# A change to a kernel

A Trainium2 kernel in raw Bass. Each change is traced through the code before it is run; then its result is given, and at the end why.

## The inputs

From the reference program:

~~~python
kernel_name = 'mk_perceiver_d2_seqx_r2_5acb4f'
~~~

The reference program's inputs, by name, type and shape:

~~~text
x: float32 [32, 32, 512]
ctx_1024: float32 [32, 257, 512]
L0_xattn_Wq: float32 [512, 512]
L0_xattn_bq: float32 [512]
L0_xattn_Wk: float32 [512, 512]
L0_xattn_bk: float32 [512]
L0_xattn_Wv: float32 [512, 512]
L0_xattn_bv: float32 [512]
L0_xattn_Wo: float32 [512, 512]
L0_xattn_bo: float32 [512]
L0_attn_Wq: float32 [512, 512]
L0_attn_Wk: float32 [512, 512]
L0_attn_Wv: float32 [512, 512]
L0_attn_gate_w: float32 [512, 512]
L0_attn_gate_b: float32 [512]
L0_attn_p_w: float32 [512, 512]
L0_attn_p_b: float32 [512]
L0_attn_out_w: float32 [512, 512]
L0_attn_out_b: float32 [512]
L0_attn_clock_w: float32 [512, 16]
L0_attn_clock_b: float32 [16]
L0_attn_ln1_g: float32 [512]
L0_attn_ln1_b: float32 [512]
L0_attn_ln2_g: float32 [512]
L0_attn_ln2_b: float32 [512]
L0_attn_mlp_w1: float32 [512, 2048]
L0_attn_mlp_b1: float32 [2048]
L0_attn_mlp_w2: float32 [2048, 512]
L0_attn_mlp_b2: float32 [512]
L0_ffn_Wg: float32 [512, 2048]
L0_ffn_bg: float32 [2048]
L0_ffn_Wu: float32 [512, 2048]
L0_ffn_bu: float32 [2048]
L0_ffn_Wd: float32 [2048, 512]
L0_ffn_bd: float32 [512]
L0_ffn_Wq: float32 [512, 512]
L0_ffn_keys: float32 [4, 64, 2, 64]
L0_ffn_down_embed: float32 [2048, 512]
L0_ffn_up_embed: float32 [2048, 512]
L1_xattn_ln_g: float32 [512]
L1_xattn_ln_b: float32 [512]
L1_xattn_Wq: float32 [512, 1024]
L1_xattn_Wkv: float32 [512, 2048]
L1_xattn_Wm: float32 [512, 1024]
L1_xattn_Wo: float32 [1024, 512]
L1_xattn_bo: float32 [512]
L1_attn_A: float32 [128]
L1_attn_Wb: float32 [512, 128]
L1_attn_bb: float32 [128]
L1_attn_Wc: float32 [128, 512]
L1_attn_bc: float32 [512]
L1_attn_Wd: float32 [512, 512]
L1_attn_bd: float32 [512]
L1_attn_Wdelta: float32 [512, 128]
L1_attn_bdelta: float32 [128]
L1_ffn_fast_b: float32 [16, 16]
L1_ffn_w_fc: float32 [2048, 512]
L1_ffn_w_proj: float32 [512, 2048]
L1_ffn_u: float32 [2048, 16]
L1_ffn_v: float32 [16, 512]
L1_ffn_gate: float32 []
~~~

## The kernel

This version passes the check below. Parts that the changes do not touch are left out, as marked.

~~~python
import numpy as np
import concourse.bass as bass
from concourse import mybir
from contextlib import ExitStack
B, L, D = 32, 32, 512
N = B * L
M = 257
KT_ = D // 128
TT = N // 128
C2 = N // 512
F = 2048
NQ = F // 512
TOPK = int(2 * np.log(L))
NKEYS, NEXP, PH = 64, 2048, 4
HD1, H1 = 64, 16
INNER = HD1 * H1
# ... lines 17 to 19 left out
PAIRS = B // 2
GROUPS = [(w, half) for w in ("dk", "dv", "dq") for half in range(2)]
# ... lines 22 to 58 left out
TABLE_AT, at = {}, 0
# ... lines 60 to 68 left out
COLUMN_AT, at = {}, 0
# ... lines 70 to 73 left out
def perceiver(nc, dram, out):
# ... lines 75 to 80 left out
    with ctx:
        def sb(name, shape, dt=f32):
            return ctx.enter_context(nc.sbuf_tensor(name, shape, dt))
        def sem(name):
            return ctx.enter_context(nc.semaphore(name))
        consts = sb("consts", [128, TABLE_COLS])
        cols = sb("cols", [128, COLUMN_COLS])
        def tab(name, rows=128):
            a, n = TABLE_AT[name]
            return consts[0:rows, a:a + n]
# ... lines 91 to 95 left out
        moments = sb("moments", [128, 96])
        scales = sb("scales", [128, 80])
        f32r = mybir.dt.float32r
        last_high, last_low = sb("last_high", [128, 4, 32], f32r), sb("last_low", [128, 4, 32], f32r)
        last_raw = tab("rot").rearrange("p (k b) -> p k b", k=4)
        with ExitStack() as until_last:
# ... lines 102 to 107 stand in the diff
                return until_last.enter_context(nc.sbuf_tensor(name, shape, f32))
            Y = shared("Y", [128, 4, N])
            XN = shared("XN", [128, 4, N])
            H = shared("H", [128, 2, 4, N])
            arena = shared("arena", [128, 6, 4, 512])
            RN = 18048
            R = shared("R", [128, RN])
        def over(n):
            until_last.enter_context(nc.sbuf_tensor(f"skip{len(skips)}", [128, n], f32))
            skips.append(n)
        skips = []
        with ExitStack() as until_last:
            def part(name, shape):
                return until_last.enter_context(nc.sbuf_tensor(name, shape, f32r))
            y_low = part("y_low", [128, 4, N])
            y_high = part("y_high", [128, 4, N])
# ... lines 124 to 128 left out
        with ExitStack() as until_last:
            def shared_r(name, shape):
                return until_last.enter_context(nc.sbuf_tensor(name, shape, f32r))
# ... lines 132 to 152 left out
        with ExitStack() as until_last:
            def rounded_part(name, shape):
                return until_last.enter_context(nc.sbuf_tensor(name, shape, f32r))
# ... lines 156 to 163 left out
        with ExitStack() as until_last:
            def small_ints(name, shape):
                return until_last.enter_context(nc.sbuf_tensor(name, shape, mybir.dt.bfloat16))
# ... lines 167 to 171 left out
        with ExitStack() as until_last:
            over(28672 + 4608)
            count_tab = small_ints("count_tab", [128, TT, NQ * 4 * PH * 2])
            over(1024)
            rank_tab = small_ints("rank_tab", [128, TT, PH * NKEYS * 2])
# ... lines 177 to 182 left out
        def region(spec, base=R, limit=RN):
            got, at = {}, 0
            for name, shape in spec:
                n = int(np.prod(shape))
                ap = base[:, at:at + n]
                if len(shape) == 2:
                    ap = ap.rearrange("p (a b) -> p a b", a=shape[0])
                elif len(shape) == 3:
                    ap = ap.rearrange("p (a b c) -> p a b c", a=shape[0], b=shape[1])
                got[name] = ap
                at += n
            assert at <= limit, (at, limit)
            return got
        banks = [ctx.enter_context(nc.psum_tensor(f"bank{i}", [128, 512], f32)) for i in range(8)]
        act_bank_full, act_bank_free = sem("act_bank_full"), sem("act_bank_free")
        dve_bank_full, dve_bank_free = sem("dve_bank_full"), sem("dve_bank_free")
# ... lines 199 to 204 left out
        values_turned, values_full = sem("values_turned"), sem("values_full")
# ... lines 206 to 212 left out
        a_std, a_var = sem("a_std"), sem("a_var")
        cx_ready, top_ready, topexp_ready = sem("cx_ready"), sem("top_ready"), sem("topexp_ready")
        w_ready, w_stored, m_loaded, mt_ready, m_zero = (sem("w_ready"), sem("w_stored"), sem("m_loaded"),
                                                         sem("mt_ready"), sem("m_zero"))
        n_var, n_std = sem("n_var"), sem("n_std")
# ... lines 218 to 224 stand in the diff
            "e_a", "e_sp", "e_cum", "e_exp", "e_hh", "e_wd", "e_wdb", "f_abs", "f_rs", "f_round", "f_tern",
            "f_vhi", "f_vlo", "f_yhi", "f_hi", "f_q", "f_lo", "f_zhi", "n_plain")}
        class Units:
            def __init__(self, banks):
                self.banks, self.at, self.n = banks, {}, 0
# ... lines 230 to 234 left out
        UA, UV = Units(banks[0:4]), Units(banks[4:8])
        loads, slot_of, load_no, uses = [], {}, {}, [0] * 6
# ... lines 237 to 246 left out
        def rows4(w, r0=0, c0=0, nc_=512):
            return dram[w][r0:r0 + 512, c0:c0 + nc_].rearrange("(k p) n -> p k n", p=128)
        for n_, w in (("aq", "L0_xattn_Wq"), ("ak", "L0_xattn_Wk"), ("av", "L0_xattn_Wv"), ("ao", "L0_xattn_Wo"),
                      ("bv", "L0_attn_Wv"), ("bq", "L0_attn_Wq"), ("bk", "L0_attn_Wk"), ("bg", "L0_attn_gate_w"),
                      ("bp", "L0_attn_p_w"), ("bo", "L0_attn_out_w")):
# ... lines 252 to 284 left out
        for g_, (w, half) in enumerate(GROUPS):
            plan((w, half), rows4(PROJ[w][0], 0, PROJ[w][1] + 512 * half), g_ % 2)
        for half in range(2):
# ... lines 288 to 297 left out
        xtm, ctm = XN[:, :, :].rearrange("p a b -> p (a b)").rearrange("p (t d) -> p t d", t=8), \
            Y[:, :, :].rearrange("p a b -> p (a b)").rearrange("p (t d) -> p t d", t=8)
        ctxT32 = Y
        VA = H[:, 0].rearrange("p a b -> p (a b)").rearrange("p (t d) -> p t d", t=8)
        first_keys = R[:, 16896:17408]
        def first_high_of(i):
            return first_high[:, i] if i < 2 else late_high[:, i - 2]
        NS = region([("st", (TT, 6)), ("mv", (TT, 2)), ("std", (1, TT)), ("std1", (1, TT)), ("ratio", (1, TT)), ("warm", (1, 1))],
# ... lines 306 to 318 stand in the diff
        RD = region([("vtail", (2, 1024)), ("pt", (4, 512))], base=R2, limit=4096)
        RD["vt"] = Y[:, :, :].rearrange("p b (a n) -> p b a n", a=4)
        kts = [R[:, 5152 * i:5152 * i + 5152].rearrange("p (o i m) -> p o i m", o=8, i=2) for i in range(2)]
        last_rows = R[:, 9248:10272]
        RDm = region([("m256", (8, 32))], base=R[:, 14400:15592], limit=1192)
        RDa = region([("p", (4, 612)), ("k", (2, 8, 64))], base=arena[:, 2:4, :, :].rearrange("p s a b -> p (s a b)"), limit=4096)
        XNf = XN[:, :, :].rearrange("p a b -> p (a b)")
        RDx = region([("o", (8, CT)), ("q", (2, 8, 64)), ("ptail", (1, 512)), ("aot", (2, 256))], base=XNf, limit=4096)
# ... lines 327 to 385 left out
        def normed(eng, l, c):
            eng.wait_ge(act_bank_free, UA.at[("feat", l, c, 3)] + 1)
        def b1_order(j):
            return [(o, c) for c in range(C2) for o in range(4)] if j == 0 else [(o, c) for o in range(4) for c in range(C2)]
        def ch(c):
            return slice(512 * c, 512 * c + 512)
        def cs(cc):
            return slice(CT * cc, CT * cc + CT)
        def tl(t):
            return slice(128 * t, 128 * t + 128)
        block = ctx.enter_context(nc.Block())
        @block.tensor
        def _(pe):
            stage = [0]
            mm = nc.tensor.matmul
# ... lines 401 to 405 left out
            def open_act(key):
                u = UA.new(key)
                if u >= 4:
                    pe.wait_ge(act_bank_free, u - 3)
                return UA.banks[u % 4]
            def open_dve(key):
                u = UV.new(key)
                if u >= 4:
                    pe.wait_ge(dve_bank_free, u - 3)
                return UV.banks[u % 4]
            def on_act(key):
                pe.wait_ge(act_bank_free, UA.at[key] + 1)
# ... lines 418 to 425 left out
            def linear(bank, w, cols_, x, xc, more=False):
                for k in range(4):
                    last = mm(bank, w[:, k, cols_], x[:, k, xc], start=(k == 0), stop=(k == 3 and not more))
                return last
# ... lines 430 to 435 left out
            def features(l, c, key="feat"):
                if c:
                    on_dve(("lt", l, 7))
                else:
                    on_act(("lt", l, 3))
                for k in range(4):
                    b = open_act((key, l, c, k))
                    for i in range(4):
                        last = nc.tensor.transpose(b[:, tl(i)], LNS[l]["z"](4 * c + i)[:, tl(k)], tab("ident"))
                    last.then_inc(act_bank_full, 1)
# ... lines 446 to 460 left out
                pe.wait_ge(S["a_xn"] if t % 2 else xn_tile, t // 2 + 1)
# ... lines 462 to 599 left out
            def values(o):
                for u in range(4):
                    if u in (2, 3) and o < 2:
                        project_half("bp", o + 2, u - 2)
                    elif u in (2, 3) and o == 2:
                        first_sums(u - 2, 1, 2)
                    elif u and o == 3:
                        first_sums(u - 1, 0, 3)
                    on_act(("s", o, 3))
                    b = open_dve(("pv", o, u))
                    for t in range(2):
                        tt = 2 * u + t
                        for h in range(4):
                            for i in range(4):
                                r = slice(32 * i, 32 * i + 32)
                                last = mm(b[r, 33 * (4 * t + h):33 * (4 * t + h) + 33], RB["p"][r, h, 32 * tt:32 * tt + 32],
                                          RB["v"][r, tt, 4 * o + h, :], start=True, stop=True, tile_position=(32 * i, 32 * i))
                    last.then_inc(dve_bank_full, 1)
# ... lines 618 to 683 left out
            def split_linear(b, name, o, high, low, c, new=False):
                n = piece_no[(name, o)]
                pe.wait_ge(S["w_low"], n + 1)
                for k in range(4):
                    if new:
                        pe.wait_ge(S["x_low"], 4 * c + k + 1)
# ... lines 690 to 693 left out
            def down(name, j, ready, first, then=None):
                for c in range(C2):
                    pe.wait_ge(ready, first + 8 * j + (4 * c + 4 if (name, j) == ("b2", 0) else 7 + c))
                    for o in range(4):
                        b = open_dve((name, j, c, o))
                        split_linear(b, (name, j), o, hid_high, hid_low, c).then_inc(dve_bank_full, 1)
                        if c == C2 - 1:
                            piece_used[piece_no[((name, j), o)]] = (dve_bank_full, UV.n)
# ... lines 702 to 713 stand in the diff
            features(2, 0)
# ... lines 715 to 736 stand in the diff
                        b = open_act(("cg", j, o, c))
                        split_linear(b, ("cg", j), o, y_high, y_low, c).then_inc(act_bank_full, 1)
                        b = open_dve(("cu", j, o, c))
                        split_linear(b, ("cu", j), o, y_high, y_low, c).then_inc(dve_bank_full, 1)
                    piece_used[piece_no[(("cg", j), o)]] = (act_bank_full, UA.n)
                    piece_used[piece_no[(("cu", j), o)]] = (dve_bank_full, UV.n)
                down("cd", j, S["h_low"], 32)
            released["pieces"] = (dve_bank_full, UV.n)
            pe.wait_ge(S["c_y"], 4 * C2)
            STEPS, LEAD, LAG = TT * NQ, 3, 5
            def factors_in(n):
# ... lines 748 to 751 left out
                linear(b[:, :], W(("ce", j)), tl(t % 4), Y, ch(t // 4)).then_inc(act_bank_full, 1)
                if t == TT - 1:
                    free_after_act(("ce", j))
            def factor_rows(n):
                j, t = n // TT, n % TT
                pe.wait_ge(S["c_p"], n + 1)
# ... lines 758 to 761 left out
            def factors_out(n):
# ... lines 763 to 774 left out
                else:
                    linear(b[:, :], W(("cf", j)), tl(t % 4), SJ[j % 3], ch(t // 4)).then_inc(dve_bank_full, 1)
# ... lines 777 to 812 left out
                    last = nc.tensor.transpose(b[:, 32 * o:32 * o + 32], last_rows[0:32, tl(o)], tab("ident", 32)[:, 0:32])
                last.then_inc(act_bank_full, 1)
            def projections():
                for g_, (w, half) in enumerate(GROUPS):
# ... lines 817 to 828 left out
                    for c in range(C2):
                        if g_ == 0:
                            pe.wait_ge(S["d_xlo"], c + 1)
                        for o in range(4):
                            n = 4 * g_ + o
                            pe.wait_ge(S["d_plo"], n + 1)
                            b = open_act((w, half, o, c))
                            for k in range(4):
                                wh, wl = high[:, o, k, :], low[:, o, k, :]
                                for i, (w_, x_) in enumerate(((wh, dx_high), (wh, dx_low), (wl, dx_high))):
                                    last = mm(b[:, :], w_, x_[:, k, ch(c)], start=(k == 0 and i == 0), stop=(k == 3 and i == 2))
                            last.then_inc(act_bank_full, 1)
# ... lines 841 to 846 stand in the diff
                    two = [open_act(("sc", bb, 2 * half + par)) for par in range(2)]
                    for c in range(4):
                        for par in range(2):
                            rows = slice(64 * par, 64 * par + 64)
                            last = mm(two[par][32 * c:32 * c + 32, 0:289], RDx["q"][rows, bb // 2 % 2, 4 * half + c, tk],
                                      batch_keys(bb)[rows, 4 * half + c, :], start=True, stop=True, tile_position=(64 * par, 32 * c))
# ... lines 853 to 866 left out
                        last = nc.tensor.transpose(b[:, tl(g)], probs(bb, g, 128 * blk, 128), tab("ident"))
# ... lines 868 to 873 left out
            def weighted(bb):
# ... lines 875 to 877 left out
                def part(lhs, rhs, first, row, stop):
                    for g in range(4):
                        for c in range(4):
# ... lines 881 to 883 left out
                            else:
                                of = rhs[:, 128 * o + 64 * par:128 * o + 64 * par + 64].rearrange("p (a n) -> p a n", a=2)
                            last = mm(b[32 * c:32 * c + 32, 64 * g:64 * g + 64].rearrange("p (a n) -> p a n", a=2),
                                      lhs[:, 128 * g + 32 * c:128 * g + 32 * c + 32], of,
# ... lines 888 to 894 stand in the diff
                if i == 0:
                    pe.wait_ge(tail_full[bb // 2 % 2], 32 * (bb // 4 + 1))
                part(RDx["ptail"][64 * i:64 * i + 33, 0], RD["vtail"][64 * i:64 * i + 33, bb // 2 % 2], False, 64 * i, True
                     ).then_inc(dve_bank_full, 1)
# ... lines 899 to 921 left out
            for pr in range(PAIRS):
                b0, b1 = 2 * pr, 2 * pr + 1
                def fill(*units):
                    if pr + 1 < PAIRS:
                        memory(pr + 1, [o for o in units if pr or o not in EARLY])
                on_dve(("mem", pr, 3))
                on_act(("mem", pr, OT1 - 1))
# ... lines 929 to 939 stand in the diff
                    output(pr // (CB // 2) - 1)
                prob_blocks(b0)
                fill(4)
                prob_blocks(b1)
                fill(5)
                if pr == PAIRS - 1:
# ... lines 946 to 971 left out
            for c in range(C2):
# ... lines 973 to 976 left out
                linear(b[:, :], e_delta_b, slice(0, 128), Y, ch(c)).then_inc(act_bank_full, 1)
# ... lines 978 to 980 left out
            for c in range(C2):
                b = open_dve(("bb", c))
                linear(b[:, :], e_delta_b, slice(128, 256), Y, ch(c)).then_inc(dve_bank_full, 1)
# ... lines 984 to 989 left out
            def ed_then(b, o, c):
                mm(b[:, :], RE["wc"][:, 0, tl(o)], RE["hh"][:, 0, ch(c)], start=False, stop=True).then_inc(dve_bank_full, 1)
            four = [(i, c) for i in range(2) for c in range(C2)]
# ... lines 993 to 1075 left out
        def _(act):
            end_stage, step = common(act, act_step)
            fn = nc.scalar.activation
            def unit(key):
                u = UA.at[key]
                act.wait_ge(act_bank_full, u + 1)
                return UA.banks[u % 4]
            def copy_out(dst, src):
                fn(dst, src, ACT.Copy).then_inc(act_bank_free, 1)
# ... lines 1085 to 1099 left out
            def features(l, c, dst=None, key="feat"):
                spec = LNS[l]
                for k in range(4):
                    b = unit((key, l, c, k))
                    x = (spec["dst"] if dst is None else dst)[:, k, ch(c)]
                    if spec["g"] and dst is None:
                        fn(x, b[:, :], ACT.Identity, scale=col(spec["g"], k), bias=col(spec["b"], k)).then_inc(act_bank_free, 1)
                    else:
                        copy_out(x, b[:, :])
# ... lines 1109 to 1205 left out
            def queries_keys(o):
                for i, w in enumerate(("bq", "bk")):
                    for c in range(C2):
                        b = unit((w, o, c))
                        fn(H[:, 0, 2 + i, ch(c)], b[:, :], ACT.Square).then_inc(S["b_sq"], 1)
                        copy_out(H[:, 0, i, ch(c)], b[:, :])
            def norm_roots(o):
                fn(norms, unit(("n", o))[:, 0:128], ACT.Sqrt).then_inc(act_bank_free, 1)
# ... lines 1214 to 1253 left out
            def normed_high(c, k):
                act.wait_ge(act_bank_free, UA.at[("feat", 1, c, k)] + 1)
                fn(xn_high[:, k, ch(c)], XN[:, k, ch(c)], ACT.Copy).then_inc(S["x_high"], 1)
            def inputs(c):
                for k in range(4):
                    b = unit(("feat", 1, c, k))
                    fn(XN[:, k, ch(c)], b[:, :], ACT.Identity, scale=col(LNS[1]["g"], k), bias=col(LNS[1]["b"], k)
                       ).then_inc(act_bank_free, 1)
# ... lines 1262 to 1273 left out
            for j in range(NQ):
                for i, (o, c) in enumerate(b1_order(j)):
# ... lines 1276 to 1279 left out
                    fn(hid_raw[:, n % 2], b[:, :], ACT.Gelu, bias=col("L0_attn_mlp_b1", 4 * j + o)).then_inc(act_bank_free, 1)
                    act.wait_ge(act_bank_free, UA.at[("b1", j, o, c)] + 1)
                    fn(hid_high[:, o, ch(c)], hid_raw[:, n % 2], ACT.Copy).then_inc(S["h_high"], 1)
                    if n == 2:
                        inputs(1)
                        for m in range(4, PIECES):
# ... lines 1286 to 1308 stand in the diff
                    act.wait_ge(S["c_fac"], n + 1)
                if n >= 3:
                    act.wait_ge(S["c_mul"], n - 2)
                into = EE[n % 3].rearrange("p (x h y b) -> p x h y b", x=4, h=PH, b=2)
                for h in range(PH):
                    for x in range(4 if h == PH - 1 else 0, 8):
                        last = fn(into[:, x // 2, h, :, x % 2], RC["Ey"][:, t, h, :], ACT.Copy,
                                  scale=RC["Ex"][:, t, h, 8 * j + x:8 * j + x + 1])
                last.then_inc(S["c_ee"], 1)
            def exponentials_of(t):
                act.wait_ge(S["c_topin"], t + 1)
                fn(RT["rep"], RT["rep"], ACT.Exp)
                fn(RT["sd"], RT["sd"], ACT.Exp).then_inc(S["c_topexp"], 1)
            def hidden_high(u):
                j, o, c = u // 8, u // 2 % 4, u % 2
                vrow(("cu", j, o, c))
                fn(hid_high[:, o, ch(c)], RC["s"][:, u % 4, :], ACT.Copy).then_inc(S["h_high"], 1)
            for j in range(NQ):
                for o in range(4):
                    for c in range(C2):
# ... lines 1329 to 1334 left out
                        fn(RC["s"][:, u % 4, :], b[:, :], ACT.Silu, bias=col("L0_ffn_bg", 4 * j + o)
                           ).then_inc(act_bank_free, 1)
# ... lines 1337 to 1351 left out
            def hidden(j, t):
                b = unit(("ce", j, t))
                fn(SJ[j % 3][:, t % 4, ch(t // 4)], b[:, :], ACT.Silu).then_inc(act_bank_free, 1)
# ... lines 1355 to 1357 left out
            act.wait_ge(dve_bank_full, UV.at[("cd", 3, C2 - 1, 3)] + 1)
# ... lines 1359 to 1361 left out
            for n in range(4, TT * NQ):
# ... lines 1363 to 1367 left out
                elif j < NQ:
                    if j >= 3 and t == 0:
                        act.wait_ge(dve_bank_full, UV.at[("cf", j - 3, TT - 1)] + 1)
                    hidden(j, t)
            act.wait_ge(S["d_last"], 16)
            fn(last_high[:, :, :], last_raw, ACT.Copy).then_inc(S["d_lhi"], 1)
            act.wait_ge(dve_bank_full, UV.at[("cf", 1, TT - 1)] + 1)
            for h in range(2):
                act.wait_ge(slot_full[slot_of[("dm", h)]], 16 * load_no[("dm", h)])
                fn(wmh[:, h], W(("dm", h)), ACT.Copy).then_inc(S["d_whi"], 1)
# ... lines 1378 to 1380 left out
            fn(cth[:, :, :, :], ct_first, ACT.Copy).then_inc(S["d_chi"], 1)
# ... lines 1382 to 1447 left out
            for pr in range(PAIRS):
                b0, b1 = 2 * pr, 2 * pr + 1
# ... lines 1450 to 1538 left out
        def _(dve):
            end_stage, step = common(dve, dve_step)
            v = nc.vector
            def unit(key):
                u = UV.at[key]
                dve.wait_ge(dve_bank_full, u + 1)
                return UV.banks[u % 4]
            def on_act(key):
                dve.wait_ge(act_bank_free, UA.at[key] + 1)
# ... lines 1548 to 1765 left out
            def spread_norm(o):
                for c in range(C2):
                    for i, x in enumerate((q, k)):
                        b = unit(("n", o, i, c))
                        v.tensor_tensor(x[:, ch(c)], b[:, :], x[:, ch(c)], ALU.mult).then_inc(dve_bank_free, 1)
            def normalise(o):
                for u in range(4):
# ... lines 1773 to 1775 left out
                    v.tensor_tensor(RB["out"][:, 2 * u:2 * u + 2, :].rearrange("p t (h n) -> p (t h) n", n=32), b[:, :, 0:32],
                                    den.unsqueeze(2).to_broadcast([128, 8, 32]), ALU.mult).then_inc(dve_bank_free, 1)
# ... lines 1778 to 1797 left out
            for c in range(C2):
                for o in range(4):
# ... lines 1800 to 1802 left out
                    v.scalar_tensor_tensor(Y[:, o, ch(c)], b[:, :], col("L0_attn_out_b", o), Y[:, o, ch(c)], ALU.add, ALU.add
                                           ).then_inc(dve_bank_free, 1)
                    if (o, c) == (0, 1):
                        statistics(1, 0)
            def inputs_low(c):
                for k in range(4):
                    dve.wait_ge(S["x_high"], 4 * c + k + 1)
                    v.tensor_tensor(xn_low[:, k, ch(c)], XN[:, k, ch(c)], xn_high[:, k, ch(c)].bitcast(f32), ALU.subtract
                                    ).then_inc(S["x_low"], 1)
# ... lines 1812 to 1819 left out
            for j in range(NQ):
                for i, (o, c) in enumerate(b1_order(j)):
                    n = 8 * j + i
                    dve.wait_ge(S["h_high"], n + 1)
                    v.tensor_tensor(hid_low[:, o, ch(c)], hid_raw[:, n % 2], hid_high[:, o, ch(c)].bitcast(f32), ALU.subtract
# ... lines 1825 to 1827 left out
                        for m in range(4, PIECES):
                            split_low(m)
                    elif n in (4, 5):
                        rows = ch(n - 4)
# ... lines 1832 to 1844 stand in the diff
                on_act(("sim", t))
                for n in range(8):
                    sim = RC["sim"][:, t, 64 * n:64 * n + 64]
                    last = v.max(RT["tv"][:, n, :], sim)
                step(last)
            def route_places(t):
                for n in range(8):
                    sim = RC["sim"][:, t, 64 * n:64 * n + 64]
# ... lines 1853 to 1868 left out
            def route_chosen(t):
# ... lines 1870 to 1872 left out
                v.tensor_tensor(RT["sd"], RC["sim"][:, t, :].rearrange("p (n k) -> p n k", n=8),
                                RT["tv"][:, :, 0:1].to_broadcast([128, 8, 64]), ALU.subtract).then_inc(S["c_topin"], 1)
# ... lines 1875 to 1895 left out
            def route_factors(t):
# ... lines 1897 to 1899 left out
                dve.wait_ge(S["c_topexp"], t + 1)
# ... lines 1901 to 1910 left out
                v.tensor_tensor(RC["Ex"][:, t], RT["sd"][:, 0:4, 0:32], rz.to_broadcast([128, PH, 32]), ALU.mult
                                ).then_inc(S["c_fac"], 1)
# ... lines 1913 to 1917 left out
            def spread(j, t):
                n = TT * j + t
                if n < TT:
                    dve.wait_ge(S["c_fac"], n + 1)
# ... lines 1922 to 1932 left out
                v.tensor_tensor(flat, chosen[:, :], EE[n % 3], ALU.mult).then_inc(S["c_mul"], 1)
# ... lines 1934 to 1953 left out
            for j in range(NQ):
                for o in range(4):
                    for c in range(C2):
# ... lines 1957 to 1962 left out
                        v.scalar_tensor_tensor(RC["s"][:, u % 4, :], b[:, :], col("L0_ffn_bu", 4 * j + o), RC["s"][:, u % 4, :],
                                               ALU.add, ALU.mult).then_inc(dve_bank_free, 1)
# ... lines 1965 to 1987 left out
            def from_factors(n):
                j, t = n // TT, n % TT
                if n >= STEPS - 4:
                    b = unit(("cf", j, t))
                    v.tensor_tensor(XT[:, :, tl(t)], b[:, :].rearrange("p (o n) -> p o n", o=4), XT[:, :, tl(t)], ALU.add
                                    ).then_inc(dve_bank_free, 1)
                else:
                    add_to_stream(("cf", j, t), t % 4, t // 4)
            def memory_low(h):
                dve.wait_ge(S["d_whi"], h + 1)
                v.tensor_tensor(wml[:, h], W(("dm", h)), wmh[:, h].bitcast(f32), ALU.subtract).then_inc(S["d_wlo"], 1)
# ... lines 1999 to 2009 left out
            v.tensor_tensor(last_low[:, :, :], last_raw, last_high[:, :, :].bitcast(f32), ALU.subtract).then_inc(S["d_llo"], 1)
# ... lines 2011 to 2016 left out
            v.tensor_tensor(ctl[:, :, :, :], ct_first, cth[:, :, :, :].bitcast(f32), ALU.subtract).then_inc(S["d_clo"], 1)
# ... lines 2018 to 2023 left out
            def d_piece_low(n):
                if n < 4 * len(GROUPS):
                    dve.wait_ge(S["d_phi"], n + 1)
                    v.tensor_tensor(dp_low[n // 4 % 2][:, n % 4], W(GROUPS[n // 4])[:, :, tl(n % 4)],
                                    dp_high[n // 4 % 2][:, n % 4].bitcast(f32), ALU.subtract).then_inc(S["d_plo"], 1)
            def turn_values(pr):
                on_act(("mem", pr, OT1 - 1))
                stored(("mem", pr, 3))
                if pr:
                    dve.wait_ge(values_full, 256 * pr)
                for i in range(2):
# ... lines 2035 to 2040 stand in the diff
                    for par in range(2):
                        u = UA.at[("sc", bb, 2 * half + par)]
                        dve.wait_ge(act_bank_full, u + 1)
                        last = v.reduce_max(small[:, x + par:x + par + 1], UA.banks[u % 4][:, 0:289], AX.X)
                    step(last)
                    v.tensor_scalar(small[:, x:x + 2], small[:, x:x + 2], -HD1 ** -0.5, None, ALU.mult).then_inc(S["d_max"], 1)
            def memory(pr, units=(2, 3)):
                for o in units:
# ... lines 2049 to 2052 left out
                    v.tensor_copy(kts[pr % 2][:, o, :, 0:256], b[:, :].rearrange("p (i m) -> p i m", i=2)).then_inc(dve_bank_free, 1)
            def weighted(bb):
                b, i = unit(("pv", bb)), bb % 2
                v.tensor_tensor(RDx["aot"][:, i, :].rearrange("p (g d) -> p g d", g=4),
                                b[:, 0:256].rearrange("p (g d) -> p g d", g=4),
                                small[:, 24 + 4 * i:28 + 4 * i].unsqueeze(2).to_broadcast([128, 4, 64]), ALU.mult
                                ).then_inc(dve_bank_free, 1)
            def output(cc):
                for o in range(4):
                    x = XT[:, o, cs(cc)]
                    v.scalar_tensor_tensor(x, unit(("dw", cc, o))[:, 0:CT], col("L1_xattn_bo", o), x, ALU.add, ALU.add
                                           ).then_inc(dve_bank_free, 1)
# ... lines 2065 to 2074 left out
                if n == 7:
                    split_low(1)
            memory(1)
            for pr in range(PAIRS):
                b0, b1 = 2 * pr, 2 * pr + 1
# ... lines 2080 to 2087 stand in the diff
                    output(pr // (CB // 2) - 1)
                for bb in (b0, b1):
                    for blk in range(2):
                        v.tensor_copy(RD["pt"][:, 2 * (bb % 2) + blk, :], unit(("prT", bb, blk))[:, :]).then_inc(dve_bank_free, 1)
                v.tensor_copy(RDx["ptail"][:, 0, :], unit(("ptail", pr))[:, :]).then_inc(dve_bank_free, 1)
                if pr + 2 < PAIRS:
# ... lines 2094 to 2106 left out
            dve.wait_ge(S["f_abs"], 2 * PAIRS)
# ... lines 2108 to 2120 left out
            def rounded_up(n, j):
                row = unit(("rs", j))
                def factors():
                    at_ = slice(512 * j, 512 * j + 512)
                    dve.wait_ge(in_small, 112)
                    v.tensor_tensor(u_row[0:LR], u_raw[0:LR, at_], row[0:LR, :], ALU.mult).then_inc(dve_bank_free, 1)
# ... lines 2127 to 2131 left out
            v.tensor_copy(proj_row, unit(("rs", "p"))[:, :]).then_inc(dve_bank_free, 1)
# ... lines 2133 to 2146 left out
            for c in range(C2):
                b = unit(("bb", c))
                v.scalar_tensor_tensor(bbar[:, ch(c)], b[:, :], col("L1_attn_bb"), dl[:, ch(c)], ALU.add, ALU.mult
                                       ).then_inc(dve_bank_free, 1)
# ... lines 2151 to 2157 left out
            dve.wait_ge(dve_bank_free, UV.at[("bb", C2 - 1)] + 1)
# ... lines 2159 to 2164 left out
            v.tensor_tensor(v_parts[:, 1], vT, v_parts[:, 0].bitcast(f32), ALU.subtract).then_inc(S["f_vlo"], 1)
# ... lines 2166 to 2218 left out
        def _(pool):
# ... lines 2220 to 2226 left out
            pool.wait_ge(dve_bank_full, UV.at[("cu", NQ - 1, 3, C2 - 1)] + 1)
            pool.wait_ge(S["h_low"], 32 + 8 * NQ)
            for c in range(C2):
                for k in range(4):
                    g.tensor_tensor(Y[:, k, ch(c)], y_high[:, k, ch(c)].bitcast(f32), y_low[:, k, ch(c)].bitcast(f32), ALU.add
                                    ).then_inc(S["c_y"], 1)
# ... lines 2233 to 2235 left out
            pool.wait_ge(act_bank_free, UA.at["m256"] + 1)
# ... lines 2237 to 2255 left out
        def _(sp):
# ... lines 2257 to 2267 left out
            sp.dma_start(ctm, dram["ctx32"]).then_inc(in_ctx32, 16)
            sp.dma_start(consts[:, :], dram["tables"]).then_inc(in_consts, 16)
            sp.dma_start(cols[:, :], dram["columns"]).then_inc(in_consts, 16)
            sp.dma_start(xtm, dram["x_tokens"]).then_inc(in_xtm, 16)
            for i in range(2):
                sp.dma_start(RA["bias"][:, i, :], dram["first_bias"][i:i + 1, :].to_broadcast([128, D])).then_inc(in_small, 16)
            load(0)
            load(1)
            sp.wait_ge(dve_bank_full, UV.at[("ldk", TT - 1)] + 1)
            sp.wait_ge(act_bank_full, UA.at[("ldk", TT - 2)] + 1)
            sp.dma_start(ctxT32[:, :, :], dram["ctx32T"]).then_inc(S["a_ctx"], 16)
            load(2)
            load(3)
            sp.dma_start(XT[:, :, :], dram["xT"].rearrange("(k p) n -> p k n", p=128)).then_inc(in_xT, 16)
# ... lines 2282 to 2294 left out
            load(5)
            load(8)
            load(4)
            sp.dma_start(RB["cw"], dram["L0_attn_clock_w"].rearrange("(k p) n -> p k n", p=128)).then_inc(in_small, 16)
            sp.wait_ge(stage_done, 4)
# ... lines 2300 to 2311 stand in the diff
                    slot_last.update({s_: "pieces" for s_ in range(2, 6)})
                load(i)
            two = dram["ctxT"].rearrange("(k p) (b m) -> p k b m", p=128, m=M)
            def load_ct(pr, dst):
                for i in range(2):
                    sp.dma_start(dst[:, :, i, :], two[:, :, 2 * pr + i, 0:256]).then_inc(S["d_ct"], 16)
            spill, value_rows = dram["spill"], dram["value_rows"]
            def load_pair(pr):
                if pr >= 2:
                    sp.wait_ge(S["d_self"], pr - 1)
                    sp.wait_ge(dve_bank_full, UV.at[("pv", 2 * (pr - 2) + 1)] + 1)
                sp.dma_start(RDa["k"][:, pr % 2].rearrange("p (g o) t -> p g (o t)", g=2), spill[0:2, pr].rearrange("g p n -> p g n")
                             ).then_inc(k_full[pr % 2], 16)
                for i in range(2):
                    sp.dma_start(RD["vtail"][64 * i:64 * i + 33, pr % 2], value_rows[2 * pr + i]).then_inc(tail_full[pr % 2], 16)
# ... lines 2327 to 2339 left out
            for g_, name in enumerate(GROUPS):
                load(at_ + g_)
                w, half = name
                if g_ == 0:
                    sp.wait_ge(act_bank_free, UA.at[("mrow", 1)] + 1)
                    sp.dma_start(value_rows[:, 0, :], last_rows[0:32, :]).then_inc(last_stored, 16)
                sp.wait_ge(act_bank_free, UA.at[(w, half, 3, C2 - 1)] + 1)
# ... lines 2347 to 2371 left out
            def move_values(pr):
                sp.wait_ge(values_turned, 4 * (pr + 1))
                if pr:
                    sp.wait_ge(dve_bank_full, UV.at[("pv", 2 * pr - 1)] + 1)
                for a in range(4):
                    for b in range(4):
                        sp.dma_start(RD["vt"][32 * b:32 * b + 32, :, a, :], value_turn[32 * a:32 * a + 32, :, b, :]
                                     ).then_inc(values_full, 16)
            for pr in range(PAIRS):
                if pr + 2 < PAIRS:
                    sp.wait_ge(S["d_clo"], pr + 2)
# ... lines 2383 to 2389 stand in the diff
            sp.wait_ge(dve_bank_full, UV.at[("mem", PAIRS - 1, 3)] + 1)
            sp.dma_start(e_delta_b, dram["L1_delta_b"].rearrange("(k p) n -> p k n", p=128)).then_inc(S["e_wdb"], 16)
            load_block(1)
            sp.dma_start(e_d, rows4("L1_attn_Wd")).then_inc(S["e_wd"], 16)
# ... lines 2394 to 2397 left out
            sp.dma_start(u_raw[0:LR, :], dram["uT"]).then_inc(in_small, 16)
            sp.dma_start(RE["wc"][:, 0, :], dram["L1_attn_Wc"]).then_inc(in_small, 16)
            sp.dma_start(vT, dram["vT"].rearrange("(k p) n -> p k n", p=128)).then_inc(in_small, 16)
            sp.dma_start(FB, dram["fast_bT"]).then_inc(in_small, 16)
# ... lines 2402 to 2404 left out
            for c in range(C2):
                for o in range(4):
                    sp.wait_ge(dve_bank_free, UV.at[("fp", NQ - 1, c, o)] + 1)
                    sp.dma_start(rows_out[:, o, ch(c)], XT[:, o, ch(c)]).then_inc(out_stored, 16)
# ... lines 2409 to 2415 stand in the diff
    got = {k: a[k] for k in _PLAIN}
    x = a["x"].reshape(N, D)
    got["x_tokens"] = np.ascontiguousarray(x.reshape(TT, 128, D).transpose(1, 0, 2))
    got["xT"] = np.ascontiguousarray(x.T)
    heads = a["ctx_1024"][:, 0:L, :].reshape(N, D)
    got["ctx32"] = np.ascontiguousarray(heads.reshape(TT, 128, D).transpose(1, 0, 2))
    got["ctx32T"] = np.ascontiguousarray(heads.T.reshape(4, 128, N).transpose(1, 0, 2))
# ... lines 2423 to 2435 left out
    got["first_bias"] = np.zeros((2, D), np.float32)
    for i, name in enumerate(("L0_xattn_bq", "L0_xattn_bk")):
        got["first_bias"][i] = a[name]
    keys = a["L0_ffn_keys"]
    kb = np.zeros((128, 4, 128), np.float32)
    for part in range(2):
        for h in range(4):
# ... lines 2443 to 2448 stand in the diff
    got["up_rows"] = np.ascontiguousarray(paired(a["L0_ffn_up_embed"]))
    got["L1_delta_b"] = np.ascontiguousarray(np.concatenate([a["L1_attn_Wdelta"], a["L1_attn_Wb"]], axis=1))
    got["w_fcT"] = np.ascontiguousarray(a["L1_ffn_w_fc"].T)
    got["w_projT"] = np.ascontiguousarray(a["L1_ffn_w_proj"].T)
    got["w_fc"], got["w_proj"] = a["L1_ffn_w_fc"], a["L1_ffn_w_proj"]
    got["vT"] = np.ascontiguousarray(a["L1_ffn_v"].T)
    got["fast_bT"] = np.zeros((16, 80), np.float32)
# ... lines 2456 to 2460 left out
def kernel(**inputs):
# ... lines 2462 to 2466 left out
    dram = {k: nc.dram_tensor(f"in_{k}", v.shape, f32, kind="ExternalInput").ap() for k, v in arrays.items()}
    dram["scratch"] = nc.dram_tensor("scratch", (32, 2048), f32).ap()
    dram["spill"] = nc.dram_tensor("spill", (len(GROUPS), PAIRS, 128, 256), f32).ap()
    dram["value_rows"] = nc.dram_tensor("value_rows", (B, 33, INNER), f32).ap()
# ... lines 2471 to 2474 left out
~~~

## The check

Each version is built for the chip and then run in the instruction-level simulator with its race detector on. The run must end, and the outputs must be finite and agree with the reference within bounds. A version can fail by a data race, a semaphore race, a deadlock, NaN or inf, wrong values, a read of memory that it has not written, or a refusal by the build. The simulator fills memory that was never written with NaN and refuses most reads of bytes that still belong to an earlier tile.

## Change 1, to the kernel above

~~~diff
--- before.py
+++ after.py
@@ -102,6 +102,8 @@
             dp_high_odd, dp_low_odd = (until_last.enter_context(nc.sbuf_tensor(n_, [128, 4, 4, 128], f32r))
                                        for n_ in ("dp_high_odd", "dp_low_odd"))
         value_turn = sb("value_turn", [128, 4, 4, 256])
+        with ExitStack() as until_last:
+            sim_high, sim_low = (until_last.enter_context(nc.sbuf_tensor(n_, [128, 4, 512], f32r)) for n_ in ("sim_high", "sim_low"))
         PIECES = 8
         with ExitStack() as until_last:
             def shared(name, shape):
@@ -218,7 +220,7 @@
         out_stored = sem("out_stored")
         S = {n: sem(n) for n in (
             "b_ckln", "b_clock", "b_gsp", "b_gcs", "b_gcp", "b_pdif", "b_pexp", "b_sq", "b_rn", "b_cos",
-            "a_khi", "a_qhi", "a_whi", "a_wlo", "a_chi", "a_clo", "a_nm", "a_xn", "a_ahi", "a_ctx", "c_topin", "c_topexp", "c_p", "c_kb", "c_fac", "c_ee", "c_mul", "c_y", "c_wq",
+            "a_khi", "a_qhi", "a_whi", "a_wlo", "a_chi", "a_clo", "a_nm", "a_xn", "a_ahi", "a_ctx", "c_topin", "c_topexp", "c_p", "c_kb", "c_fac", "c_ee", "c_mul", "c_y", "c_wq", "c_simw",
             "w_high", "w_low", "x_high", "x_low", "h_high", "h_low",
             "d_self", "d_zero", "d_max", "d_ct", "d_chi", "d_clo", "d_whi", "d_wlo", "d_last",
             "d_lhi", "d_llo", "d_xhi", "d_xlo", "d_phi", "d_plo",
@@ -306,13 +308,14 @@
                     base=moments, limit=96)
         RB = region([("v", (8, 16, 33)), ("ot", (4, N)), ("reset", (1, N)), ("ck", (1, N)), ("p", (4, 256)), ("p2", (1, N)),
                      ("out", (8, 128)), ("rg", (1, N)), ("cw", (4, 16)), ("t", (2, N)), ("pm", (1, 32)), ("lg", (1, N))])
-        RC = region([("sim", (8, 512)), ("kb", (4, 128)), ("count_tab", (8, 64)), ("Ex", (8, PH, 32)), ("rank_tab", (8, 256)),
+        RC = region([("sim", (8, 512)), ("spare", (4, 128)), ("count_tab", (8, 64)), ("Ex", (8, PH, 32)), ("rank_tab", (8, 256)),
                      ("Ey", (8, PH, 64)), ("eq", (1, 2048)), ("s", (4, 512)), ("xv", (1, 8)),
                      ("pj", (2, 512)), ("tv", (8, 8)), ("ti", (8, 8)), ("cand", (PH, 64)), ("rep", (PH, 64)),
                      ("t8", (PH, 8)), ("na", (PH, 8)), ("z", (1, 4)), ("rz", (1, 4)), ("ge", (PH, 8)), ("rs", (PH, 8)),
                      ("sd", (8, 64)), ("sel", (PH, 64)), ("chosen", (1, 1024))])
         RT = RC
         CWQ = XN[:, 2:4].rearrange("p a b -> p (a b)").rearrange("p (k n) -> p k n", k=4)
+        key_blocks = R[:, 17408:17408 + 512].rearrange("p (j n) -> p j n", j=4)
         hid_raw = R[:, 16384:16384 + 1024].rearrange("p (i n) -> p i n", i=2)
         SJ = [H[:, 0], H[:, 1], XN]
         R2 = R[:, 10304:14400]
@@ -702,12 +705,22 @@
                             if then is not None and o == 1:
                                 on_dve((name, j, 0, 3))
                                 token_rows(then, 0)
+            def key_weights(k):
+                if k == 0:
+                    pe.wait_ge(S["c_wq"], 16)
+                    pe.wait_ge(S["c_kb"], 16)
+                b = open_dve(("simw", k))
+                for i in range(4):
+                    last = mm(b[:, tl(i)], CWQ[:, i, tl(k)], key_blocks[:, i, :], start=True, stop=True)
+                last.then_inc(dve_bank_full, 1)
             for j in range(NQ):
                 for o, c in b1_order(j):
                     b = open_act(("b1", j, o, c))
                     split_linear(b, ("b1", j), o, xn_high, xn_low, c, (j, o) == (0, 0)).then_inc(act_bank_full, 1)
                     if c == C2 - 1:
                         piece_used[piece_no[(("b1", j), o)]] = (act_bank_full, UA.n)
+                        if j == 1:
+                            key_weights(o)
                     if j == 0 and o == 2 and c == 0:
                         features(1, 1)
                 down("b2", j, S["h_low"], 0, 2 if j == NQ - 1 else None)
@@ -715,22 +728,18 @@
             on_dve(("b2", NQ - 1, 1, 3))
             token_rows(2, 1)
             end_stage()
-            pe.wait_ge(S["c_wq"], 16)
             for c in range(C2):
-                normed(pe, 2, c)
-                for o in range(4):
-                    if (o, c) == (3, 0):
-                        features(2, 1)
-                    b = open_act(("cq", o, c))
-                    linear(b[:, :], CWQ, tl(o), Y, ch(c)).then_inc(act_bank_full, 1)
-            on_act(("cq", 3, C2 - 1))
-            pe.wait_ge(S["c_kb"], 16)
-            for t in range(TT):
-                b = open_act(("sim", t))
-                for j in range(4):
-                    last = mm(b[:, tl(j)], H[:, 0, j, tl(t)], RC["kb"][:, j, :], start=True, stop=True)
-                last.then_inc(act_bank_full, 1)
-            pe.wait_ge(S["x_low"], 5 * C2)
+                if c:
+                    features(2, 1)
+                four = [open_act(("sim", 4 * c + i)) for i in range(4)]
+                for k in range(4):
+                    on_act(("feat", 2, c, k))
+                    for i in range(4):
+                        t = 4 * c + i
+                        for n, (y_, w_) in enumerate(((y_high, sim_high), (y_low, sim_high), (y_high, sim_low))):
+                            last = mm(four[i][:, :], y_[:, k, tl(t)], w_[:, k, :], start=(k == 0 and n == 0), stop=(k == 3 and n == 2))
+                        if k == 3:
+                            last.then_inc(act_bank_full, 1)
             for j in range(NQ):
                 for o in range(4):
                     for c in range(C2):
@@ -841,6 +850,14 @@
                             if c == 0 and n == 1:
                                 last_memory()
                     dp_used[g_] = (act_bank_full, UA.n)
+            def value_blocks(bb):
+                for blk in range(2):
+                    for half in range(2):
+                        b = open_dve(("vt", bb, blk, half))
+                        for o in range(4):
+                            last = nc.tensor.transpose(b[:, tl(o)], kts[bb // 2 % 2][:, 4 * half + o, bb % 2, 128 * blk:128 * blk + 128],
+                                                       tab("ident"))
+                        last.then_inc(dve_bank_full, 1)
             def attention_scores(bb):
                 tk = slice(32 * (bb % 2), 32 * (bb % 2) + 32)
                 for half in range(2):
@@ -888,7 +905,7 @@
                                       start=(first and g == 0), stop=stop, tile_position=(row or 0, 32 * c),
                                       skip_group_check=True)
                     return last
-                if i == 0:
+                if i == 0 and bb // 2 < PAIRS - 1:
                     pe.wait_ge(values_full, 256 * (bb // 2 + 1))
                 part(RD["pt"][:, 2 * i], RD["vt"][:, 2 * i], True, None, False)
                 part(RD["pt"][:, 2 * i + 1], RD["vt"][:, 2 * i + 1], False, None, False)
@@ -929,11 +946,15 @@
                 pe.wait_ge(q_full[pr % 2], 16 * (pr // 2 + 1))
                 pe.wait_ge(S["d_self"], pr + 1)
                 attention_scores(b0)
+                if pr == PAIRS - 1:
+                    value_blocks(b0)
                 fill(2)
                 fill(0, 1)
                 if pr:
                     out_rows(pr - 1)
                 attention_scores(b1)
+                if pr == PAIRS - 1:
+                    value_blocks(b1)
                 fill(3)
                 if pr and pr % (CB // 2) == 0:
                     on_act(("ot", pr - 1))
@@ -1286,23 +1307,25 @@
                             split_high(m)
                     if c == C2 - 1:
                         split_high(piece_no[(("b1", j), o)] + PIECES)
+                        if j == 1:
+                            act.wait_ge(dve_bank_full, UV.at[("simw", o)] + 1)
+                            fn(sim_high[:, o, :], UV.banks[UV.at[("simw", o)] % 4][:, :], ACT.Copy).then_inc(S["c_simw"], 1)
                 for o in range(4):
                     if j == NQ - 1 and o == 2:
                         warm()
                         deviations(2, 0)
                     split_high(piece_no[(("b2", j), o)] + PIECES)
-            features(2, 0)
+            def features_high(c):
+                for k in range(4):
+                    fn(y_high[:, k, ch(c)], unit(("feat", 2, c, k))[:, :], ACT.Copy).then_inc(S["x_high"], 1)
+            features_high(0)
             end_stage()
             deviations(2, 1)
             for c in range(C2):
-                for o in range(4):
-                    if (o, c) == (3, 0):
-                        features(2, 1)
-                    copy_out(H[:, 0, o, ch(c)], unit(("cq", o, c))[:, :])
-            for c in range(C2):
-                fn(y_high[:, :, ch(c)], Y[:, :, ch(c)], ACT.Copy).then_inc(S["x_high"], 1)
-            for t in range(TT):
-                copy_out(RC["sim"][:, t, :], unit(("sim", t))[:, :])
+                if c:
+                    features_high(1)
+                for t in range(4 * c, 4 * c + 4):
+                    copy_out(RC["sim"][:, t, :], unit(("sim", t))[:, :])
             def products(n):
                 j, t = n // TT, n % TT
                 if n < TT:
@@ -1832,13 +1855,20 @@
                         step(v.tensor_tensor(XT[:, :, rows], XT[:, :, rows], Y[:, :, rows], ALU.add))
                     if c == C2 - 1:
                         split_low(piece_no[(("b1", j), o)] + PIECES)
+                        if j == 1:
+                            dve.wait_ge(S["c_simw"], o + 1)
+                            v.tensor_tensor(sim_low[:, o, :], unit(("simw", o))[:, :], sim_high[:, o, :].bitcast(f32),
+                                            ALU.subtract).then_inc(dve_bank_free, 1)
                 down("b2", "L0_attn_mlp_b2", j, 2 if j == NQ - 1 else None)
+            def features_low(c):
+                for k in range(4):
+                    dve.wait_ge(S["x_high"], 4 * C2 + 4 * c + k + 1)
+                    v.tensor_tensor(y_low[:, k, ch(c)], UA.banks[UA.at[("feat", 2, c, k)] % 4][:, :],
+                                    y_high[:, k, ch(c)].bitcast(f32), ALU.subtract).then_inc(act_bank_free, 1)
+            features_low(0)
             end_stage()
             second_half(2)
-            for c in range(C2):
-                dve.wait_ge(S["x_high"], 4 * C2 + c + 1)
-                v.tensor_tensor(y_low[:, :, ch(c)], Y[:, :, ch(c)], y_high[:, :, ch(c)].bitcast(f32), ALU.subtract
-                                ).then_inc(S["x_low"], 1)
+            features_low(1)
             v.tensor_copy(iota8, tab("iota").unsqueeze(2).to_broadcast([128, 64, 8]))
             step(v.tensor_copy(rank8[:, 0, :], tab("rank")))
             def route_maxima(t):
@@ -2035,6 +2065,12 @@
                     for blk in range(2):
                         keys = kts[pr % 2][:, :, i, 128 * blk:128 * blk + 128].rearrange("p o (b k) -> p b o k", b=4)
                         v.transpose(value_turn[:, 2 * i + blk].rearrange("p b (o k) -> p b o k", o=8), keys).then_inc(values_turned, 1)
+            def values(bb):
+                for blk in range(2):
+                    for half in range(2):
+                        b = unit(("vt", bb, blk, half))
+                        v.tensor_copy(RD["vt"][:, 2 * (bb % 2) + blk, :, 128 * half:128 * half + 128].rearrange("p a (o n) -> p o a n", o=4),
+                                      b[:, :].rearrange("p (o a n) -> p o a n", o=4, a=4)).then_inc(dve_bank_free, 1)
             def maxima(bb):
                 for half in range(2):
                     x = 16 + 4 * (bb % 2) + 2 * half
@@ -2080,8 +2116,15 @@
                 maxima(b0)
                 if pr and pr + 1 < PAIRS:
                     memory(pr + 1, (2,))
-                turn_values(pr)
+                if pr < PAIRS - 1:
+                    turn_values(pr)
+                else:
+                    dve.wait_ge(values_full, 256 * pr)
+                    dve.wait_ge(dve_bank_full, UV.at[("pv", 2 * pr - 1)] + 1)
+                    values(b0)
                 maxima(b1)
+                if pr == PAIRS - 1:
+                    values(b1)
                 if pr and pr + 1 < PAIRS:
                     memory(pr + 1, (3,))
                 if pr and pr % (CB // 2) == 0:
@@ -2300,12 +2343,13 @@
             first_split = [i for i, l_ in enumerate(loads) if l_[0] == ("cg", 0)][0]
             for i in range(9, first_split):
                 load(i)
-            sp.wait_ge(S["x_low"], 4 * C2)
-            sp.dma_start(CWQ, rows4("L0_ffn_Wq")).then_inc(S["c_wq"], 16)
+                if loads[i][0] == ("b1", 1):
+                    sp.wait_ge(S["x_low"], 4 * C2)
+                    sp.dma_start(CWQ, rows4("wqT")).then_inc(S["c_wq"], 16)
+                    sp.dma_start(key_blocks, dram["key_blocks"]).then_inc(S["c_kb"], 16)
             load(first_split)
             load(first_split + 1)
             sp.wait_ge(stage_done, 4 * 3)
-            sp.dma_start(RC["kb"], dram["key_blocks"]).then_inc(S["c_kb"], 16)
             sp.dma_start(last_raw, dram["ctx_lastT"].rearrange("(k p) b -> p k b", p=128)).then_inc(S["d_last"], 16)
             for i in range(first_split + 2, D_FIRST):
                 if loads[i][0] == ("ce", 2):
@@ -2383,7 +2427,8 @@
                     load_ct(pr + 2, ct)
                 if pr + 1 < PAIRS:
                     load_pair(pr + 1)
-                move_values(pr)
+                if pr < PAIRS - 1:
+                    move_values(pr)
                 load_sums(2 * pr)
                 load_sums(2 * pr + 1)
             sp.wait_ge(act_bank_full, UA.at[("mem", PAIRS - 1, OT1 - 1)] + 1)
@@ -2409,7 +2454,7 @@
             sp.wait_ge(out_stored, 16 * 4 * C2)
 _PLAIN = ["L0_xattn_Wq", "L0_xattn_Wk", "L0_xattn_Wv", "L0_xattn_Wo", "L0_attn_Wq", "L0_attn_Wk", "L0_attn_Wv",
           "L0_attn_gate_w", "L0_attn_p_w", "L0_attn_out_w", "L0_attn_clock_w", "L0_attn_mlp_w1", "L0_attn_mlp_w2",
-          "L0_ffn_Wg", "L0_ffn_Wu", "L0_ffn_Wd", "L0_ffn_Wq", "L1_xattn_Wq", "L1_xattn_Wkv",
+          "L0_ffn_Wg", "L0_ffn_Wu", "L0_ffn_Wd", "L1_xattn_Wq", "L1_xattn_Wkv",
           "L1_xattn_Wm", "L1_xattn_Wo", "L1_attn_Wc", "L1_attn_Wd"]
 def layouts(inputs):
     a = {k: np.ascontiguousarray(v) for k, v in inputs.items()}
@@ -2443,6 +2488,7 @@
             o = 64 * (h % 2)
             kb[o:o + 64, 2 * part + h // 2, o:o + 64] = keys[h, :, part, :].T
     got["key_blocks"] = kb
+    got["wqT"] = np.ascontiguousarray(a["L0_ffn_Wq"].T)
     def paired(rows):
         return rows.reshape(NEXP // 128, 2, NKEYS, D).transpose(0, 2, 1, 3).reshape(NEXP, D)
     got["downT"] = np.ascontiguousarray(paired(a["L0_ffn_down_embed"]).T)
~~~

### Trace

**Step 1. The hunks in order.**
- a: `sim_high, sim_low`, each [128, 4, 512] f32r, are allocated in a closing ExitStack after `value_turn`, before the stack that holds `Y`.
- b: semaphore `c_simw` is added.
- c: `RC["kb"]` becomes `spare`; `key_blocks` is R[17408:17920].
- d: PE gains `key_weights(k)`, one UV bank `("simw", k)` for each o at j == 1.
- e: PE drops `cq`; `sim` is summed straight from `y_high`, `y_low`, `sim_high` and `sim_low`.
- f: PE `value_blocks`, no `values_full` wait for the last pair, and two calls in the last pair.
- g: ACT copies `simw` to `sim_high`; `features_high` writes `y_high`.
- h: DVE writes `sim_low`; `features_low` writes `y_low` from the UA bank and frees it.
- i: DVE `values(bb)` fills `RD["vt"]` for the last pair.
- j: SP loads `wqT` and `key_blocks` before the load of `("b1", 1)`, and drops the last `move_values`.
- k: host side, `wqT` is added and `L0_ffn_Wq` is dropped.

**Step 2. Sizes and addresses of the new tensors.**
`sim_high` is 4*512*4 = 8192 bytes per partition, and so is `sim_low`: 16384 together. They are released at once, so they reserve nothing and share bytes with whatever is allocated next. `value_turn` was already taken by `sb` from `ctx`, so its 16384 bytes lie below them. The next allocation at that level is `Y = shared("Y", [128, 4, N])`, 4*1024*4 = 16384 bytes. Sim therefore lies exactly on `Y`.

The following stack begins with `y_low = part("y_low", [128, 4, N])`, also at that base, and then `y_high`, which lies on `XN`. The old in-place subtraction `y_low[:, :, ch(c)], Y[:, :, ch(c)], y_high...` fits this layout.

In floats from the base, `sim_high[:, k]` is 512k to 512k+512, `sim_low[:, k]` is 2048+512k onward, and `y_low[:, k, ch(c)]` is 1024k+512c onward. Question: are sim and `y_low` live together? Step 5 runs it.

**Step 3. The production of sim.**
PE at j == 1, o == 0 waits `c_wq` and `c_kb` at 16. SP issues both after `x_low` >= 8, when the `xn_low` subtractions have read XN, so CWQ in XN[2:4] can be overwritten there.

The matmul lhsT is `CWQ[:, i, tl(k)]`, rows of Wq transposed, and the rhs is key block i. The bank then holds Wq times the keys for rows of tile k, 4*128 = 512 columns, one bank. ACT waits `dve_bank_full` for the unit, copies to `sim_high[:, o]` and increments `c_simw`. DVE waits o+1, subtracts and frees. PSUM reads by ACT and DVE are in sequence. The last trip, o = 3, is alike.

The last visible use of `Y` before this is `XT[:, :, rows] ... Y[:, :, rows]` at n = 4 and 5, with j = 0. Nothing printed uses `Y` between that and the new writes, though lines there are left out.

**Step 4. Bank and semaphore counts around the features.**
`x_high` stands at 8 after `normed_high`; `features_high` adds one per k, and DVE waits 8 + 4c + k + 1. That agrees: 9 first, 16 last.

`act_bank_free` is now raised by DVE for feature units. Could increments from two engines mix? The DVE increment for feature k follows ACT's `x_high`, which follows ACT's earlier frees. ACT's next free is the copy of a `sim` unit, which PE fills only after opening its bank. PE opens four `sim` units before any matmul, and `open_act` waits u-3, which means that unit four back is free. The four back are exactly feature units k = 0 to 3. Every feature must be freed before the first `sim` matmul of that c, so the counts are ordered.

The removed PE wait on `x_low` is covered too, since those frees come from the `y_low` writes.

**Step 5. The sim matmuls, run with addresses.**
For c = 0, `features_low(0)` writes y_low floats 0–511, 1024–1535, 2048–2559 and 3072–3583. In sim terms these are `sim_high[:, 0]`, `sim_high[:, 2]`, `sim_low[:, 0]` and `sim_low[:, 2]`. By step 4 all four writes finish before the first matmul.

At k = 0 PE runs `mm(four[i], y_high[:, 0, tl(i)], sim_high[:, 0, :])`. The right operand is now `y_low[:, 0, 0:512]`, a rounding remainder of the features, instead of the key weights. k = 2 is spoiled alike; k = 1 and k = 3 still hold the weights.

For c = 1, `features_low(1)` writes floats 512–1023, 1536–2047, 2560–3071 and 3584–4095, so all eight slices are lost. The sims of tokens 512–1023 come wholly from products of features with remainders.

Is it a race instead? Writes of c = 0 precede the reads by the bank waits. Writes of c = 1 follow feature transposes that PE issues after the c = 0 matmuls; the Trainium skill's TensorE page says matmuls complete in program order. The earlier sim writes precede too: DVE's own by the bank waits, through PE's wait on `dve_bank_free` and DVE's later waits on `dve_bank_full`, and ACT's through `c_simw`. All is ordered, so the detector has nothing here and the spoiled values are deterministic. They are finite, since every byte has been written.

**Step 6. Consequence.**
ACT copies the banks to `RC["sim"]`, and `route_maxima` takes the top entries per head. Half the tokens are ranked on rounding-sized noise and the other half lose half the contraction. The selected experts differ, so the routed sum added to `XT` differs.

**Step 7. The last pair's values.**
`value_blocks` puts `kts[p, 4*half+o, i, 128*blk+m]` at bank [m, 128*o+p], with p = 32a+n. `values` sends it to `vt[m, 2i+blk, a, 128*half+32*o+n]`. The old route gave vt[32b+k, blk, a, 32*o8+x] with o8 = 4*half+o, so the indices agree.

DVE waits `values_full` 256*15 and `("pv", 29)` before overwriting `vt`, so earlier DMAs and readers are done. The four `vt` units per batch fit the four UV banks, and DVE reaches them after `maxima`, which needs only scores already issued. PE's wait before `weighted` reads `vt` is in lines left out; `prT` copies follow `values` on DVE.

**Step 8. `key_blocks` in R.**
Floats 17408–17920 lie within 18048 and past `hid_raw`, which ends at 17408. They touch the tail of `RB`'s `lg` (16608–17632), an attention buffer finished before the MLP as far as the printed lines show.

**Step 9. Weighing.**
The certain fault is the placement of `sim_high` and `sim_low` on the bytes of `y_low`, overwritten before `sim` matmuls that need them. The waits order these accesses, so no race comes first, and no NaN or hang follows. The forecast is a run that ends with finite but wrong outputs. A smaller possibility is a race in unseen lines that touch `Y`.

Verdict before the run: it gives wrong values (chance of passing: 4 in 100).

### Result

The version read memory that it had not written, or went out of bounds.

~~~text
RuntimeError: Attempt to read data for sbuf tensor sim_high (id: 17) accessed memory that's potentially conflicting with
  - y_low (line 123, 
~~~

## Trying a fix

Step 5 found it, with step 2's addresses: the message's `sim_high` lies on `y_low`, whose `features_low` writes take the bytes before the `sim` matmuls. The printed message is cut after `line 123,`. The weights need bytes idle until the projections; those of `value_turn` have exactly their size.

~~~diff
--- before.py
+++ after.py
@@ -102,7 +102,7 @@
             dp_high_odd, dp_low_odd = (until_last.enter_context(nc.sbuf_tensor(n_, [128, 4, 4, 128], f32r))
                                        for n_ in ("dp_high_odd", "dp_low_odd"))
-        value_turn = sb("value_turn", [128, 4, 4, 256])
         with ExitStack() as until_last:
             sim_high, sim_low = (until_last.enter_context(nc.sbuf_tensor(n_, [128, 4, 512], f32r)) for n_ in ("sim_high", "sim_low"))
+        value_turn = sb("value_turn", [128, 4, 4, 256])
         PIECES = 8
         with ExitStack() as until_last:
~~~

Allocated before `value_turn`, the two 8192-byte tensors fill its 16384 bytes, also those of `dp_high_odd` and `dp_low_odd`, and leave `y_low` alone. Later addresses and the space total stay. All printed users of those bytes come after ACT has waited for the `sim` banks. The remaining risk is a left-out early use of them, or a second fault that this one hid, such as one in the last pair's values. Chance of passing: 90 in 100.

The patched version passed the check.

The run confirms that the sim pair is safe in the bytes of `value_turn` under this check; the patched version was not run on a chip. The patch cures the fault: it moves an address, adds no wait and gives up no part of the change. The printed lines show no second place to mend. That the bytes are idle until the projections rests on printed users, which the pass supports. The weights themselves need them only until the last `sim` matmul, so "need bytes idle until the projections" asked for more than was needed.

## Why change 1 failed

The rule is the check's own: the simulator "refuses most reads of bytes that still belong to an earlier tile". Most reads of bytes written under one name are refused under another name until the bytes are written under that other name. Before the change no key weights lay there: the `sim` matmuls read `H[:, 0]` and `RC["kb"]`, and `y_low` replaced only features that had been used. A chip has no such refusal by anything printed; it would multiply by the remainders and give wrong scores (not run).

The trace in hindsight. Step 2 found the overlap and step 5 the overwritten slices; step 5's "They are finite, since every byte has been written" holds for the bytes but does not settle the read. The forecast drawn from it assumed that the simulator objects only to bytes never written, so that ordered overwrites would run through to a comparison. The check's list of failures names "a read of memory that it has not written", the class under which the result is reported, and a read under `sim_high` of bytes last written under `y_low` is refused before any value is compared. The false step is step 9's forecast of "a run that ends with finite but wrong outputs". Step 1 also has a slip in hunk j that does not bear on the failure: the loop runs `load(i)` first, so SP loads `wqT` and `key_blocks` after it issues the load of `("b1", 1)`, not before. Step 6 describes what would follow without the refusal. The patched version passed with the code of steps 3, 4 and 7 unchanged.

To carry over. When a change places a tensor in a closed allocation stack so that it shares bytes with others, list every tensor allocated over those bytes, earlier or later, and check that none of them, the new one included, is written between another's write and the last read of what that write left. If one is, on bytes that the read takes, this simulator refuses most such reads by name, ahead of any wrong value.
